# A change to a kernel

A Trainium2 kernel in Tile. Each change is traced through the code before it is run; then its result is given, and at the end why.

## The inputs

From the reference program:

~~~python
kernel_name = 'mk_seq_preln_d1_jaxref_r4_86b858'
def setup_inputs(seed: int=0):
    np.random.seed(seed)
    _w = jnp.asarray
    def _L0_attn_setup():
        import math
        import jax, jax.numpy as jnp
        import numpy as np
        N_EMBD = 256
        N_HEAD = 16
        HEAD_DIM = N_EMBD // N_HEAD
        def alibi_slopes(n_heads):
            start = 2.0 ** (-2.0 ** (-(math.log2(n_heads) - 3)))
            return np.array([start * start ** i for i in range(n_heads)], dtype=np.float32)
        key = jax.random.key(seed)
        k1, k2, k3 = jax.random.split(key, 3)
        B, T, C = (2, 512, N_EMBD)
        x = jax.random.normal(k1, (B, T, C), dtype=jnp.float32)
        w_attn = jax.random.normal(k2, (3 * C, C), dtype=jnp.float32) * (1.0 / math.sqrt(C))
        w_proj = jax.random.normal(k3, (C, C), dtype=jnp.float32) * (1.0 / math.sqrt(C))
        return {'x': x, 'w_attn': w_attn, 'w_proj': w_proj}
    _L0_attn_in = _L0_attn_setup()
    def _L0_ffn_setup():
        import jax, jax.numpy as jnp
        import numpy as np
        H = 16
        E = 8
        EPS = 1e-05
        def _layernorm(x, g, b):
            mu = jnp.mean(x, axis=-1, keepdims=True)
            var = jnp.mean(jnp.square(x - mu), axis=-1, keepdims=True)
            return (x - mu) * jax.lax.rsqrt(var + EPS) * g + b
        key = jax.random.key(seed)
        T, B, C = (256, 8, 256)
        ks = jax.random.split(key, 12)
        s = 0.02
        return {'x': jax.random.normal(ks[0], (T, B, C), jnp.float32), 'in_proj_w': jax.random.normal(ks[1], (3 * C, C), jnp.float32) * s, 'in_proj_b': jnp.zeros((3 * C,), jnp.float32), 'out_w': jax.random.normal(ks[2], (C, C), jnp.float32) * s, 'out_b': jnp.zeros((C,), jnp.float32), 'ln1_g': jnp.ones((C,), jnp.float32), 'ln1_b': jnp.zeros((C,), jnp.float32), 'router_w': jax.random.normal(ks[3], (E, C), jnp.float32) * s, 'router_b': jnp.zeros((E,), jnp.float32), 'w1': jax.random.normal(ks[4], (E, C, C), jnp.float32) * s, 'b1': jnp.zeros((E, C), jnp.float32), 'w2': jax.random.normal(ks[5], (E, C, C), jnp.float32) * s, 'b2': jnp.zeros((E, C), jnp.float32), 'ln2_g': jnp.ones((C,), jnp.float32), 'ln2_b': jnp.zeros((C,), jnp.float32)}
    _L0_ffn_in = _L0_ffn_setup()
    _d = {'L0_attn_x': _L0_attn_in['x'], 'L0_attn_w_attn': _L0_attn_in['w_attn'], 'L0_attn_w_proj': _L0_attn_in['w_proj'], 'L0_ffn_in_proj_w': _L0_ffn_in['in_proj_w'], 'L0_ffn_in_proj_b': _L0_ffn_in['in_proj_b'], 'L0_ffn_out_w': _L0_ffn_in['out_w'], 'L0_ffn_out_b': _L0_ffn_in['out_b'], 'L0_ffn_ln1_g': _L0_ffn_in['ln1_g'], 'L0_ffn_ln1_b': _L0_ffn_in['ln1_b'], 'L0_ffn_router_w': _L0_ffn_in['router_w'], 'L0_ffn_router_b': _L0_ffn_in['router_b'], 'L0_ffn_w1': _L0_ffn_in['w1'], 'L0_ffn_b1': _L0_ffn_in['b1'], 'L0_ffn_w2': _L0_ffn_in['w2'], 'L0_ffn_b2': _L0_ffn_in['b2'], 'L0_ffn_ln2_g': _L0_ffn_in['ln2_g'], 'L0_ffn_ln2_b': _L0_ffn_in['ln2_b']}
    _x0 = _d['L0_attn_x']
    _d['L0_attn_x'] = jax.random.normal(jax.random.fold_in(jax.random.key(seed), 1), (4, 1024, 256), dtype=_x0.dtype)
    del _x0
    return _d
~~~

## The kernel

This version passes the check below.

~~~python
import math
from contextlib import ExitStack
import concourse.bass as bass
import concourse.tile as tile
from concourse import mybir
from concourse._compat import with_exitstack
F32 = mybir.dt.float32
BF16 = mybir.dt.bfloat16
AF = mybir.ActivationFunctionType
ALU = mybir.AluOpType
AX = mybir.AxisListType
PSUM = bass.MemoryType.PSUM
P = 128
B, T, C = 4, 1024, 256
H, D, E = 16, 16, 8
S = 32
G = H // 4
NT = T // P
CC = C // P
QC = 512
EPS = 1e-5
MASKED = -1e30
EXP_ZERO = -126 * math.log(2.0)
IDENT, MASK_Q, MASK_K, K_ROWS, SLOPES, Q_ROW, IOTA, EARLIER = (
    0, P, 2 * P, 3 * P, 3 * P + T, 3 * P + T + G, 3 * P + T + G + 1, 3 * P + T + G + 1 + E,
)
N_CONST = EARLIER + E * E
B_IN, B_OUT, G1, B1, G2, B2, RB = 0, 3 * C, 4 * C, 5 * C, 6 * C, 7 * C, 8 * C
N_ROWS = 8 * C + E
@with_exitstack
def tile_layer(ctx: ExitStack, tc: tile.TileContext, x, wq, wk, wv, wp, w_in, w_out, w_r,
               w1, b1, w2, b2, rows, consts, pick, out):
    nc = tc.nc
    pool = lambda name, bufs, **k: tc.tile_pool(name=name, bufs=bufs, **k)
    keep = ctx.enter_context(pool("keep", 1))
    small = ctx.enter_context(pool("small", 4))
    con = keep.tile([P, N_CONST], F32, tag="con", name="con")
    xs = [keep.tile([P, NT, C], F32, tag=f"x{b}", name=f"x{b}") for b in range(B)]
    x_in = lambda b: x[b].rearrange("(n p) c -> p n c", p=P)
    half = NT // 2
    nc.sync.dma_start(xs[0][:, :half], x_in(0)[:, :half])
    nc.scalar.dma_start(con, consts)
    nc.sync.dma_start(xs[0][:, half:], x_in(0)[:, half:])
    first = ExitStack()
    pad = first.enter_context(pool("pad", 1))
    def load(name, src, shape, engine=nc.sync, into=keep):
        t = into.tile(shape, F32, tag=name, name=name)
        engine.dma_start(t, src)
        return t
    wq_sb = load("wq", wq, [P, CC, G * P], nc.scalar, pad)
    wk_sb = load("wk", wk, [P, CC, G * P], nc.scalar, pad)
    wv_sb = load("wv", wv, [P, CC, C], nc.scalar, pad)
    for b in range(1, B):
        nc.sync.dma_start(xs[b], x_in(b))
    wp_sb = load("wp", wp, [P, CC, C], into=pad)
    w_in_sb = load("w_in", w_in, [P, CC, 3 * C])
    w_out_sb = load("w_out", w_out, [P, CC, C])
    w_r_sb = load("w_r", w_r, [P, CC, E])
    b1_sb = load("b1", b1, [P, E * CC])
    b2_sb = load("b2", b2, [E, C])
    pick_sb = load("pick", pick, [E, E * P])
    row_sb = load("rows", rows.partition_broadcast(P), [P, N_ROWS])
    ident = con[:, IDENT:IDENT + P]
    bf = keep.tile([P, 3 * P], BF16, tag="bf", name="bf")
    nc.vector.tensor_copy(bf, con[:, IDENT:IDENT + 3 * P])
    ident_bf, mask_q, mask_k = (bf[:, i * P:(i + 1) * P] for i in range(3))
    k_rows = con[:, K_ROWS:K_ROWS + T]
    pick_bf = keep.tile([E, E * P], BF16, tag="pick_bf", name="pick_bf")
    nc.vector.tensor_copy(pick_bf, pick_sb)
    eps = keep.tile([P, 1], F32, tag="eps", name="eps")
    nc.gpsimd.memset(eps, EPS)
    def row(at, n=C):
        return row_sb[:, at:at + n]
    def normalised(dst, src, n, name):
        stats = small.tile([P, NT, 6], F32, tag="stats", name=f"stats_{name}")
        mv = small.tile([P, NT, 2], F32, tag="mv", name=f"mv_{name}")
        rstd = small.tile([P, NT], F32, tag="rstd", name=f"rstd_{name}")
        for i in range(n):
            nc.vector.bn_stats(stats[:, i], src(i))
            nc.vector.bn_aggr(mv[:, i], stats[:, i])
        nc.scalar.activation(rstd[:, :n], mv[:, :n, 1], AF.Sqrt, bias=eps)
        nc.vector.reciprocal(rstd[:, :n], rstd[:, :n])
        for i in range(n):
            nc.vector.tensor_scalar(
                dst(i), src(i), mv[:, i, 0:1], rstd[:, i:i + 1], ALU.subtract, ALU.mult
            )
    def flipped(dst, src, psum, tag, name, copy):
        for cc in range(CC):
            pt = psum.tile([P, QC], F32, tag=tag, name=f"{name}_{cc}")
            for i in range(4):
                nc.tensor.transpose(
                    pt[:, i * P:(i + 1) * P], src[:, i, cc * P:(cc + 1) * P], ident
                )
            copy(dst[:, cc], pt)
    with first as part:
        act = part.enter_context(pool("act", 2))
        heads = part.enter_context(pool("heads", 3))
        probs = part.enter_context(pool("probs", 4))
        ps_s = part.enter_context(pool("ps_s", 3, space=PSUM))
        ps_v = part.enter_context(pool("ps_v", 1, space=PSUM))
        ps_m = part.enter_context(pool("ps_m", 1, space=PSUM))
        values, lowest = [], []
        for n in range(2):
            v = pad.tile([P, NT, H, S], F32, tag=f"v{n}", name=f"v{n}")
            nc.gpsimd.memset(v, 0.0)
            nc.gpsimd.memset(v[:, :, :, D:D + 1], 1.0)
            values.append(v)
            m = pad.tile([P, NT, P], F32, tag=f"low{n}", name=f"low{n}")
            nc.gpsimd.memset(m, 0.0)
            lowest.append(m)
        turned, ready = {}, {}
        def prepare(b):
            xt = act.tile([P, CC, T], F32, tag="xt", name=f"xt_{b}")
            turned[b] = xt
            for hf in range(2):
                xn = act.tile([P, half, C], F32, tag="xn", name=f"xn_{b}_{hf}")
                normalised(
                    lambda i: xn[:, i], lambda i: xs[b][:, hf * half + i], half, f"{b}_{hf}"
                )
                yield
                flipped(
                    xt[:, :, hf * QC:(hf + 1) * QC], xn, ps_m, "m", f"xtp_{b}_{hf}",
                    nc.vector.tensor_copy,
                )
                yield
            for i in range(NT):
                pm = ps_m.tile([P, QC], F32, tag="m", name=f"vp_{b}_{i}")
                for cc in range(CC):
                    nc.tensor.matmul(
                        pm[:, :C], xt[:, cc, i * P:(i + 1) * P], wv_sb[:, cc],
                        start=cc == 0, stop=cc == CC - 1,
                    )
                nc.scalar.copy(
                    values[b % 2][:, i, :, 0:D],
                    pm[:, :C].rearrange("p (h d) -> p h d", d=D),
                )
                if i % 2:
                    yield
        def largest(b, g):
            name = f"{b}_{g}"
            xt = turned[b]
            qt = heads.tile([P, T], F32, tag="q", name=f"q_{name}")
            kt = heads.tile([P, T], F32, tag="k", name=f"k_{name}")
            for hf in range(T // QC):
                at = slice(hf * QC, (hf + 1) * QC)
                for w, t in ((wq_sb, qt), (wk_sb, kt)):
                    pm = ps_m.tile([P, QC], F32, tag="m", name=f"qkp_{name}")
                    for cc in range(CC):
                        nc.tensor.matmul(
                            pm, w[:, cc, g * P:(g + 1) * P], xt[:, cc, at],
                            start=cc == 0, stop=cc == CC - 1,
                        )
                    if t is qt:
                        nc.vector.tensor_scalar(
                            qt[:, at], pm, 1.0 / math.sqrt(D), con[:, Q_ROW:Q_ROW + 1],
                            ALU.mult, ALU.add,
                        )
                    else:
                        nc.vector.scalar_tensor_tensor(
                            kt[:, at], k_rows[:, at], con[:, SLOPES + g:SLOPES + g + 1], pm,
                            ALU.mult, ALU.add,
                        )
                    yield
            part_low = small.tile([P, 2, NT, 4], F32, tag="part_low", name=f"low_{name}")
            nc.gpsimd.memset(part_low[:, 1, :half], 3e38)
            for i in range(NT):
                for c in range(i // half + 1):
                    own = c == i // half
                    width = (i % half + 1) * P if own else QC
                    for pair in range(2):
                        ps = ps_s.tile([P, 2, QC], F32, tag="s", name=f"sq_{name}")
                        for j in range(2):
                            r = slice((2 * pair + j) * S, (2 * pair + j + 1) * S)
                            nc.tensor.matmul(
                                ps[:, j, :width], qt[r, i * P:(i + 1) * P],
                                kt[r, c * QC:c * QC + width], start=True, stop=not own,
                            )
                        for j in range(2 if own else 0):
                            nc.tensor.matmul(
                                ps[:, j, width - P:width], ident_bf, mask_q,
                                start=False, stop=True,
                            )
                        nc.vector.tensor_reduce(
                            part_low[:, c, i, 2 * pair:2 * pair + 2], ps[:, :, :width],
                            AX.X, ALU.max, negate=True,
                        )
                        yield
            m = lowest[g % 2]
            nc.vector.tensor_tensor(
                m.rearrange("p i (j s) -> p i j s", s=S)[:, :, :, D + 1],
                part_low[:, 0], part_low[:, 1], ALU.min,
            )
            for hf in range(2):
                pm = ps_m.tile([P, QC], F32, tag="m", name=f"mp_{name}")
                for i in range(half):
                    nc.tensor.transpose(
                        pm[:, i * P:(i + 1) * P], m[:, hf * half + i], ident
                    )
                at = slice(hf * QC, (hf + 1) * QC)
                nc.vector.tensor_tensor(qt[:, at], qt[:, at], pm, ALU.add)
                yield
            ready[b, g] = qt, kt
        def attend(b, g, ys):
            qt, kt = ready.pop((b, g))
            vt = values[b % 2]
            name = f"{b}_{g}"
            for c in range(T // QC):
                n_k = half * (c + 1)
                pv = ps_v.tile([P, QC], F32, tag="v", name=f"pv_{name}")
                def weigh(kb, off, pair, pt):
                    for j in range(2):
                        h = 2 * pair + j
                        nc.tensor.matmul(
                            pv[h * S:(h + 1) * S, off:], vt[:, kb, 4 * g + h], pt[:, j, off:],
                            start=kb == 0, stop=kb == n_k - 1,
                        )
                waiting = []
                for kb in range(n_k):
                    own = kb >= half * c
                    off = (kb - half * c) * P if own else 0
                    for pair in range(2):
                        ps = ps_s.tile([P, 2, QC], F32, tag="s", name=f"sk_{name}")
                        for j in range(2):
                            r = slice((2 * pair + j) * S, (2 * pair + j + 1) * S)
                            nc.tensor.matmul(
                                ps[:, j, off:], kt[r, kb * P:(kb + 1) * P],
                                qt[r, c * QC + off:(c + 1) * QC], start=True, stop=not own,
                            )
                        for j in range(2 if own else 0):
                            nc.tensor.matmul(
                                ps[:, j, off:off + P], ident_bf, mask_k, start=False, stop=True
                            )
                        pt = probs.tile([P, 2, QC], F32, tag="p", name=f"p_{name}")
                        nc.scalar.activation(pt[:, :, off:], ps[:, :, off:], AF.Exp)
                        waiting.append((kb, off, pair, pt))
                        if len(waiting) > 2:
                            weigh(*waiting.pop(0))
                    yield
                for w in waiting:
                    weigh(*w)
                yt = act.tile([P, QC], F32, tag="yt", name=f"yt_{name}")
                nc.scalar.copy(yt, pv)
                pm = ps_m.tile([P, 4, 4, S], F32, tag="m", name=f"yp_{name}")
                for i in range(4):
                    nc.tensor.transpose(
                        pm[:, i].rearrange("p j s -> p (j s)"), yt[:, i * P:(i + 1) * P], ident
                    )
                share = small.tile([P, 4, 4], F32, tag="share", name=f"share_{name}")
                nc.vector.reciprocal(share, pm[:, :, :, D])
                nc.vector.tensor_tensor(
                    ys[c][:, :, g * 4 * D:(g + 1) * 4 * D].rearrange(
                        "p i (j d) -> p i j d", d=D
                    ),
                    pm[:, :, :, 0:D],
                    share.unsqueeze(3).to_broadcast([P, 4, 4, D]),
                    ALU.mult,
                )
                yield
        def project(b, ys):
            for c in range(T // QC):
                yc = act.tile([P, CC, QC], F32, tag="yc", name=f"yc_{b}_{c}", bufs=1)
                flipped(yc, ys[c], ps_m, "m", f"ycp_{b}_{c}", nc.vector.tensor_copy)
                for i in range(half):
                    pm = ps_m.tile([P, QC], F32, tag="m", name=f"op_{b}_{c}")
                    for cc in range(CC):
                        nc.tensor.matmul(
                            pm[:, :C], yc[:, cc, i * P:(i + 1) * P], wp_sb[:, cc],
                            start=cc == 0, stop=cc == CC - 1,
                        )
                    at = xs[b][:, c * half + i]
                    nc.vector.tensor_tensor(at, at, pm[:, :C], ALU.add)
        def ahead(b, g):
            if b < B:
                if g == 0:
                    yield from prepare(b)
                yield from largest(b, g)
        def steps(gen, n):
            for _ in range(n):
                if next(gen, gen) is gen:
                    return
        steps(ahead(0, 0), 1000)
        for b in range(B):
            ys = [
                act.tile([P, half, C], F32, tag="ys", name=f"ys_{b}_{c}", bufs=3)
                for c in range(T // QC)
            ]
            for g in range(G):
                nxt = ahead(b + (g + 1) // G, (g + 1) % G)
                for _ in attend(b, g, ys):
                    steps(nxt, 3)
                steps(nxt, 1000)
            project(b, ys)
    with ExitStack() as part:
        wts = part.enter_context(pool("wts", 1))
        act = part.enter_context(pool("fact", 2))
        ps_q = part.enter_context(pool("ps_q", 1, space=PSUM))
        ps_t = part.enter_context(pool("ps_t", 2, space=PSUM))
        ps_h = part.enter_context(pool("ps_h", 2, space=PSUM))
        ps_o = part.enter_context(pool("ps_o", 1, space=PSUM))
        w1_sb = wts.tile([P, E, CC, C], F32, tag="w1", name="w1")
        w2_sb = wts.tile([P, E, CC, C], F32, tag="w2", name="w2")
        for e in range(0, E, 4):
            nc.sync.dma_start(w1_sb[:, e:e + 4], w1[:, e:e + 4])
        for e in range(0, E, 4):
            nc.sync.dma_start(w2_sb[:, e:e + 4], w2[:, e:e + 4])
        def wide(a):
            return a.unsqueeze(1).to_broadcast([P, B] + list(a.shape)[1:])
        state = [dict() for _ in range(NT)]
        def front(i):
            st = state[i]
            u = act.tile([P, B, C], F32, tag="u", name=f"u_{i}", bufs=1)
            normalised(lambda t: u[:, t], lambda t: xs[t][:, i], B, f"u_{i}")
            ut = act.tile([P, CC, QC], F32, tag="ut", name=f"ut_{i}")
            flipped(ut, u, ps_t, "t", f"utp_{i}", nc.scalar.copy)
            nc.gpsimd.tensor_tensor(u, u, wide(row(B_OUT)), ALU.add)
            qkv = act.tile([P, B, 3 * C], F32, tag="qkv", name=f"qkv_{i}", bufs=1)
            for t in range(B):
                pq = ps_q.tile([P, 2 * QC], F32, tag="q", name=f"qkvp_{i}_{t}")
                for lo, hi in ((0, QC), (QC, 3 * C)):
                    for cc in range(CC):
                        nc.tensor.matmul(
                            pq[:, lo:hi], ut[:, cc, t * P:(t + 1) * P], w_in_sb[:, cc, lo:hi],
                            start=cc == 0, stop=cc == CC - 1,
                        )
                nc.vector.tensor_tensor(qkv[:, t], pq[:, :3 * C], row(B_IN, 3 * C), ALU.add)
            yield
            sc = act.tile([P, B, B, H], F32, tag="sc", name=f"sc_{i}")
            for t in range(B):
                pr = act.tile([P, B, C], F32, tag="pr", name=f"pr_{i}_{t}")
                nc.gpsimd.tensor_tensor(pr, wide(qkv[:, t, 0:C]), qkv[:, :, C:2 * C], ALU.mult)
                nc.vector.tensor_reduce(
                    sc[:, t], pr.rearrange("p s (h d) -> p s h d", d=D), AX.X, ALU.add
                )
            over_s = lambda a: a.rearrange("p t s h -> p t h s")
            top = small.tile([P, B, H], F32, tag="top", name=f"top_{i}")
            each_s = lambda a: a.unsqueeze(2).to_broadcast([P, B, B, H])
            nc.vector.tensor_reduce(top, over_s(sc), AX.X, ALU.max)
            nc.vector.tensor_tensor(sc, sc, each_s(top), ALU.subtract)
            nc.scalar.activation(sc, sc, AF.Exp, scale=1.0 / math.sqrt(D))
            tot = small.tile([P, B, H], F32, tag="tot", name=f"tot_{i}")
            nc.vector.tensor_reduce(tot, over_s(sc), AX.X, ALU.add)
            nc.vector.reciprocal(tot, tot)
            nc.vector.tensor_tensor(sc, sc, each_s(tot), ALU.mult)
            ctx_ = act.tile([P, B, C], F32, tag="ctx", name=f"ctx_{i}", bufs=1)
            for t in range(B):
                pr = act.tile([P, B, C], F32, tag="pr", name=f"pv_{i}_{t}")
                nc.gpsimd.tensor_tensor(
                    pr.rearrange("p s (h d) -> p s h d", d=D),
                    qkv[:, :, 2 * C:3 * C].rearrange("p s (h d) -> p s h d", d=D),
                    sc[:, t].unsqueeze(3).to_broadcast([P, B, H, D]),
                    ALU.mult,
                )
                nc.vector.tensor_reduce(
                    ctx_[:, t], pr.rearrange("p s c -> p c s"), AX.X, ALU.add
                )
            yield
            ct = act.tile([P, CC, QC], F32, tag="ut", name=f"ct_{i}")
            flipped(ct, ctx_, ps_t, "t", f"ctp_{i}", nc.scalar.copy)
            for t in range(B):
                pm = ps_t.tile([P, QC], F32, tag="t", name=f"ao_{i}_{t}")
                for cc in range(CC):
                    nc.tensor.matmul(
                        pm[:, :C], ct[:, cc, t * P:(t + 1) * P], w_out_sb[:, cc],
                        start=cc == 0, stop=cc == CC - 1,
                    )
                nc.vector.tensor_tensor(u[:, t], u[:, t], pm[:, :C], ALU.add)
            h = act.tile([P, B, C], F32, tag="h", name=f"h_{i}")
            normalised(lambda t: h[:, t], lambda t: u[:, t], B, f"h_{i}")
            nc.gpsimd.tensor_tensor(h, h, wide(row(G1)), ALU.mult)
            nc.gpsimd.tensor_tensor(h, h, wide(row(B1)), ALU.add)
            yield
            ht = act.tile([P, CC, QC], F32, tag="ht", name=f"ht_{i}")
            flipped(ht, h, ps_t, "t", f"htp_{i}", nc.scalar.copy)
            pm = ps_t.tile([P, QC], F32, tag="t", name=f"rp_{i}")
            for t in range(B):
                for cc in range(CC):
                    nc.tensor.matmul(
                        pm[:, t * E:(t + 1) * E], ht[:, cc, t * P:(t + 1) * P], w_r_sb[:, cc],
                        start=cc == 0, stop=cc == CC - 1,
                    )
            key = small.tile([P, B, E], F32, tag="key", name=f"key_{i}")
            best = small.tile([P, B], F32, tag="best", name=f"best_{i}")
            each_e = lambda a: a.unsqueeze(2).to_broadcast([P, B, E])
            nc.vector.tensor_tensor(
                key, pm[:, :B * E].rearrange("p (t e) -> p t e", e=E), wide(row(RB, E)), ALU.add
            )
            nc.vector.tensor_reduce(best, key, AX.X, ALU.max)
            nc.vector.tensor_tensor(key, key, each_e(best), ALU.subtract)
            nc.vector.tensor_scalar_max(key, key, EXP_ZERO)
            before = act.tile([P, B, E, E], F32, tag="before", name=f"before_{i}", bufs=1)
            equal = act.tile([P, B, E, E], F32, tag="equal", name=f"equal_{i}", bufs=1)
            other = key.unsqueeze(2).to_broadcast([P, B, E, E])
            own = key.unsqueeze(3).to_broadcast([P, B, E, E])
            nc.vector.tensor_tensor(before, other, own, ALU.is_gt)
            nc.vector.tensor_tensor(equal, other, own, ALU.is_equal)
            flat = lambda a: a.rearrange("p t e f -> p t (e f)")
            nc.vector.tensor_tensor(
                flat(equal), flat(equal), wide(con[:, EARLIER:EARLIER + E * E]), ALU.mult
            )
            nc.vector.tensor_tensor(before, before, equal, ALU.add)
            rank = small.tile([P, B, E], F32, tag="rank", name=f"rank_{i}")
            nc.vector.tensor_reduce(rank, before, AX.X, ALU.add)
            iota = wide(con[:, IOTA:IOTA + E])
            nc.vector.tensor_scalar(rank, rank, 1.5, None, ALU.is_lt)
            nc.vector.tensor_tensor(rank, rank, iota, ALU.mult)
            nc.vector.tensor_reduce(best, rank, AX.X, ALU.max)
            hot = small.tile([P, B, E], BF16, tag="hot", name=f"hot_{i}")
            nc.vector.tensor_tensor(hot, iota, each_e(best), ALU.is_equal)
            pm = ps_t.tile([P, QC], F32, tag="t", name=f"hp_{i}")
            for t in range(B):
                nc.tensor.matmul(
                    pm[0:E, t * P:(t + 1) * P], hot[:, t], ident_bf, start=True, stop=True
                )
            hot_t = act.tile([E, QC], F32, tag="hot_t", name=f"hot_t_{i}")
            hot_bf = act.tile([E, QC], BF16, tag="hot_bf", name=f"hot_bf_{i}")
            nc.scalar.copy(hot_t, pm[0:E, :])
            nc.scalar.copy(hot_bf, pm[0:E, :])
            st.update(h=h, ht=ht, hot_t=hot_t, hot_bf=hot_bf)
            yield
        def experts(i):
            st = state[i]
            ht, hot_bf = st["ht"], st["hot_bf"]
            st["he"] = []
            for e in range(E):
                pb = ps_t.tile([P, QC], F32, tag="t", name=f"pick_{i}_{e}")
                nc.tensor.matmul(
                    pb, pick_bf[:, e * P:(e + 1) * P], hot_bf, start=True, stop=True
                )
                he = act.tile([P, CC, QC], F32, tag="he", name=f"he_{i}_{e}", bufs=E)
                for fc in range(CC):
                    ph = ps_h.tile([P, QC], F32, tag="h", name=f"hid_{i}_{e}_{fc}")
                    for cc in range(CC):
                        nc.tensor.matmul(
                            ph, w1_sb[:, e, cc, fc * P:(fc + 1) * P], ht[:, cc],
                            start=cc == 0, stop=cc == CC - 1,
                        )
                    ge = act.tile([P, QC], F32, tag="ge", name=f"ge_{i}_{e}_{fc}", bufs=3)
                    at = e * CC + fc
                    nc.scalar.activation(ge, ph, AF.Gelu, bias=b1_sb[:, at:at + 1])
                    nc.vector.tensor_tensor(he[:, fc], ge, pb, ALU.mult)
                st["he"].append(he)
                yield
            h = st["h"]
            for t in range(B):
                po = ps_o.tile([P, QC], F32, tag="o", name=f"moe_{i}_{t}")
                for e in range(E):
                    for fc in range(CC):
                        nc.tensor.matmul(
                            po[:, :C], st["he"][e][:, fc, t * P:(t + 1) * P], w2_sb[:, e, fc],
                            start=e == 0 and fc == 0, stop=False,
                        )
                nc.tensor.matmul(
                    po[:, :C], st["hot_t"][:, t * P:(t + 1) * P], b2_sb, start=False, stop=True
                )
                nc.vector.tensor_tensor(h[:, t], h[:, t], po[:, :C], ALU.add)
                yield
            o = act.tile([P, B, C], F32, tag="o", name=f"o_{i}", bufs=1)
            normalised(lambda t: o[:, t], lambda t: h[:, t], B, f"o_{i}")
            nc.gpsimd.tensor_tensor(o, o, wide(row(G2)), ALU.mult)
            nc.gpsimd.tensor_tensor(o, o, wide(row(B2)), ALU.add)
            for t in range(B):
                nc.gpsimd.tensor_tensor(o[:, t], o[:, t], xs[t][:, i], ALU.add)
            nc.sync.dma_start(
                out.rearrange("t (i p) c -> i p t c", p=P)[i], o
            )
            st.clear()
        for _ in front(0):
            pass
        for i in range(NT):
            nxt = front(i + 1) if i + 1 < NT else iter(())
            for n, _ in enumerate(experts(i)):
                if n % 3 == 0:
                    next(nxt, None)
            for _ in nxt:
                pass
def _constants():
    import numpy as np
    start = 2.0 ** (-2.0 ** (-(math.log2(H) - 3)))
    slopes = np.array([start * start ** i for i in range(H)], dtype=np.float32)
    p = np.arange(P)
    con = np.zeros((P, N_CONST), np.float32)
    con[:, IDENT:IDENT + P] = np.eye(P)
    later = p[None, :] > p[:, None]
    con[:, MASK_Q:MASK_Q + P] = np.where(later, MASKED, 0.0)
    con[:, MASK_K:MASK_K + P] = np.where(later.T, MASKED, 0.0)
    con[:, K_ROWS:K_ROWS + T] = np.arange(T) - T // 2
    con[p % S == D + 1, K_ROWS:K_ROWS + T] = 1.0
    for h in range(H):
        con[h % 4 * S + D, SLOPES + h // 4] = slopes[h]
    con[p % S == D + 1, SLOPES:SLOPES + G] = 1.0
    con[p % S == D, Q_ROW] = 1.0
    con[:, IOTA:IOTA + E] = 1 + np.arange(E)
    con[:, EARLIER:EARLIER + E * E] = np.tril(np.ones((E, E)), -1).ravel()
    pick = np.repeat(np.eye(E, dtype=np.float32), P, axis=1)
    return con, pick
def kernel(**inputs):
    import numpy as np
    import concourse.bacc as bacc
    from concourse.bass_utils import run_bass_kernel_spmd
    a = {k: np.asarray(v) for k, v in inputs.items()}
    def turned(w):
        return w.T.reshape(CC, P, -1).transpose(1, 0, 2)
    def slotted(w):
        wide = np.zeros((H, S, C), w.dtype)
        wide[:, :D] = w.reshape(H, D, C)
        return turned(wide.reshape(H * S, C))
    w_attn = a["L0_attn_w_attn"]
    con, pick = _constants()
    arrays = {
        "x": a["L0_attn_x"],
        "wq": slotted(w_attn[:C]),
        "wk": slotted(w_attn[C:2 * C]),
        "wv": turned(w_attn[2 * C:]),
        "wp": turned(a["L0_attn_w_proj"]),
        "w_in": turned(a["L0_ffn_in_proj_w"]),
        "w_out": turned(a["L0_ffn_out_w"]),
        "w_r": turned(a["L0_ffn_router_w"]),
        "w1": np.stack([turned(w) for w in a["L0_ffn_w1"]], 1),
        "b1": a["L0_ffn_b1"].reshape(E * CC, P).T,
        "w2": np.stack([turned(w) for w in a["L0_ffn_w2"]], 1),
        "b2": a["L0_ffn_b2"],
        "rows": np.concatenate([
            a["L0_ffn_" + k]
            for k in ("in_proj_b", "out_b", "ln1_g", "ln1_b", "ln2_g", "ln2_b", "router_b")
        ]),
        "consts": con,
        "pick": pick,
    }
    arrays = {f"in_{k}_dram": np.ascontiguousarray(v) for k, v in arrays.items()}
    nc = bacc.Bacc("TRN2", target_bir_lowering=False, num_devices=1)
    args = [
        nc.dram_tensor(k, v.shape, mybir.dt.from_np(v.dtype), kind="ExternalInput").ap()
        for k, v in arrays.items()
    ]
    args.append(nc.dram_tensor("out_0_dram", (B, T, C), F32, kind="ExternalOutput").ap())
    with tile.TileContext(nc) as tc:
        tile_layer(tc, *args)
    r = run_bass_kernel_spmd(nc, [arrays], core_ids=[0])
    return r.results[0]["out_0_dram"]
~~~

## The check

Each version is built for the chip and then run in the instruction-level simulator with its race detector on. The run must end, and the outputs must be finite and agree with the reference within bounds. A version can fail by a data race, a semaphore race, a deadlock, NaN or inf, wrong values, a read of memory that it has not written, or a refusal by the build. The simulator fills memory that was never written with NaN and refuses most reads of bytes that still belong to an earlier tile. Tile gives a tile its slot at its first write; tiles of one tag take their slots in the order in which the code first writes them, while other ready work may be reordered; a deadlock over slots is found when the kernel is built.

## Change 1, to the kernel above

~~~diff
--- before.py
+++ after.py
@@ -6,6 +6,7 @@
 from concourse._compat import with_exitstack
 F32 = mybir.dt.float32
 BF16 = mybir.dt.bfloat16
+I32 = mybir.dt.int32
 AF = mybir.ActivationFunctionType
 ALU = mybir.AluOpType
 AX = mybir.AxisListType
@@ -20,6 +21,11 @@
 QC = 512
 EPS = 1e-5
 MASKED = -1e30
+ROWS = B * T
+ROW = 2 * C + 4
+N_FULL = ROWS // P
+N_TILES = N_FULL + E - 1
+NOWHERE = float(1 << 20)
 EXP_ZERO = -126 * math.log(2.0)
 IDENT, MASK_Q, MASK_K, K_ROWS, SLOPES, Q_ROW, IOTA, EARLIER = (
     0, P, 2 * P, 3 * P, 3 * P + T, 3 * P + T + G, 3 * P + T + G + 1, 3 * P + T + G + 1 + E,
@@ -56,17 +62,13 @@
     w_in_sb = load("w_in", w_in, [P, CC, 3 * C])
     w_out_sb = load("w_out", w_out, [P, CC, C])
     w_r_sb = load("w_r", w_r, [P, CC, E])
-    b1_sb = load("b1", b1, [P, E * CC])
     b2_sb = load("b2", b2, [E, C])
-    pick_sb = load("pick", pick, [E, E * P])
     row_sb = load("rows", rows.partition_broadcast(P), [P, N_ROWS])
     ident = con[:, IDENT:IDENT + P]
     bf = keep.tile([P, 3 * P], BF16, tag="bf", name="bf")
     nc.vector.tensor_copy(bf, con[:, IDENT:IDENT + 3 * P])
     ident_bf, mask_q, mask_k = (bf[:, i * P:(i + 1) * P] for i in range(3))
     k_rows = con[:, K_ROWS:K_ROWS + T]
-    pick_bf = keep.tile([E, E * P], BF16, tag="pick_bf", name="pick_bf")
-    nc.vector.tensor_copy(pick_bf, pick_sb)
     eps = keep.tile([P, 1], F32, tag="eps", name="eps")
     nc.gpsimd.memset(eps, EPS)
     def row(at, n=C):
@@ -305,15 +307,76 @@
             nc.sync.dma_start(w2_sb[:, e:e + 4], w2[:, e:e + 4])
         def wide(a):
             return a.unsqueeze(1).to_broadcast([P, B] + list(a.shape)[1:])
-        state = [dict() for _ in range(NT)]
+        w1_flat = w1_sb.rearrange("p e c f -> p (e c f)")
+        w2_flat = w2_sb.rearrange("p e c f -> p (e c f)")
+        def const(name, shape, dtype=F32):
+            return wts.tile(shape, dtype, tag=name, name=name)
+        def numbered(name, shape, pattern, up=0, base=0, dtype=F32):
+            n = const(name + "_i", shape, I32)
+            nc.gpsimd.iota(n, pattern=pattern, base=base, channel_multiplier=up)
+            if dtype is I32:
+                return n
+            t = const(name, shape, dtype)
+            nc.vector.tensor_copy(t, n)
+            return t
+        own_p = numbered("own_p", [P, 1], [[0, 1]], up=1)
+        numbers = numbered("numbers", [P, N_TILES], [[1, N_TILES]])
+        firsts = numbered("firsts", [P, N_FULL], [[P, N_FULL]])
+        iota0 = numbered("iota0", [P, E], [[1, E]])
+        region = numbered("region", [P, E], [[ROWS, E]])
+        token = numbered("token", [P, B], [[T, B]], up=1)
+        lower = const("lower", [P, P], BF16)
+        nc.vector.tensor_scalar(lower, con[:, MASK_Q:MASK_Q + P], -1.0, None, ALU.is_lt)
+        ones_bf = const("ones_bf", [P, P], BF16)
+        nc.vector.memset(ones_bf, 1.0)
+        one_e = const("one_e", [P, E])
+        nc.vector.memset(one_e, 1.0)
+        minus_half = const("minus_half", [P, 1])
+        nc.vector.memset(minus_half, -0.5)
+        so_far = const("so_far", [P, E], BF16)
+        nc.vector.memset(so_far, 0.0)
+        own_e = const("own_e", [P, 1])
+        mod_i = const("mod_i", [P, 1], I32)
+        nc.gpsimd.iota(mod_i, pattern=[[0, 1]], base=0, channel_multiplier=1)
+        nc.vector.tensor_single_scalar(mod_i, mod_i, E - 1, op=ALU.bitwise_and)
+        nc.vector.tensor_copy(own_e, mod_i)
+        def in_three(name, src):
+            three = const(name, [3 * E, C], BF16)
+            rest = const(name + "_rest", [E, C])
+            nc.vector.tensor_copy(rest, src)
+            for k in range(3):
+                piece = const(f"{name}_{k}", [E, C], BF16)
+                nc.vector.tensor_copy(piece, rest)
+                nc.sync.dma_start(three[k * E:(k + 1) * E], piece)
+                if k < 2:
+                    nc.vector.tensor_tensor(rest, rest, piece, ALU.subtract)
+            return three
+        b1_rows = const("b1_rows", [E, C])
+        nc.sync.dma_start(
+            b1_rows.rearrange("e (c p) -> e c p", p=P), b1.rearrange("p (e c) -> e c p", c=CC)
+        )
+        b1_bf = in_three("b1_bf", b1_rows)
+        b2_bf = in_three("b2_bf", b2_sb)
+        dram = part.enter_context(pool("dram", 1, space=bass.MemoryType.DRAM))
+        routed = dram.tile([E * ROWS, ROW], F32, tag="routed", name="routed")
+        given = []
+        for n in range(4):
+            t = const(f"given{n}", [P, ROW])
+            nc.gpsimd.memset(t, 0.0)
+            given.append(t)
         def front(i):
-            st = state[i]
-            u = act.tile([P, B, C], F32, tag="u", name=f"u_{i}", bufs=1)
+            row_ = act.tile([P, B, ROW], F32, tag="row", name=f"row_{i}")
+            for t in range(B):
+                nc.gpsimd.tensor_tensor(
+                    row_[:, t, C:2 * C], xs[t][:, i], row(B2), ALU.add
+                )
+            nc.gpsimd.tensor_scalar_add(row_[:, :, 2 * C], token, float(i * P))
+            u = act.tile([P, B, C], F32, tag="u", name=f"u_{i}")
             normalised(lambda t: u[:, t], lambda t: xs[t][:, i], B, f"u_{i}")
             ut = act.tile([P, CC, QC], F32, tag="ut", name=f"ut_{i}")
             flipped(ut, u, ps_t, "t", f"utp_{i}", nc.scalar.copy)
             nc.gpsimd.tensor_tensor(u, u, wide(row(B_OUT)), ALU.add)
-            qkv = act.tile([P, B, 3 * C], F32, tag="qkv", name=f"qkv_{i}", bufs=1)
+            qkv = act.tile([P, B, 3 * C], F32, tag="qkv", name=f"qkv_{i}")
             for t in range(B):
                 pq = ps_q.tile([P, 2 * QC], F32, tag="q", name=f"qkvp_{i}_{t}")
                 for lo, hi in ((0, QC), (QC, 3 * C)):
@@ -364,7 +427,7 @@
                         start=cc == 0, stop=cc == CC - 1,
                     )
                 nc.vector.tensor_tensor(u[:, t], u[:, t], pm[:, :C], ALU.add)
-            h = act.tile([P, B, C], F32, tag="h", name=f"h_{i}")
+            h = row_[:, :, 0:C]
             normalised(lambda t: h[:, t], lambda t: u[:, t], B, f"h_{i}")
             nc.gpsimd.tensor_tensor(h, h, wide(row(G1)), ALU.mult)
             nc.gpsimd.tensor_tensor(h, h, wide(row(B1)), ALU.add)
@@ -406,73 +469,149 @@
             nc.vector.tensor_reduce(best, rank, AX.X, ALU.max)
             hot = small.tile([P, B, E], BF16, tag="hot", name=f"hot_{i}")
             nc.vector.tensor_tensor(hot, iota, each_e(best), ALU.is_equal)
-            pm = ps_t.tile([P, QC], F32, tag="t", name=f"hp_{i}")
+            pm = ps_t.tile([P, QC], F32, tag="t", name=f"place_{i}")
+            place = pm[:, :B * E].rearrange("p (t e) -> p t e", e=E)
+            nc.tensor.matmul(place, lower, hot, start=True, stop=False)
+            for t in range(B - 1):
+                nc.tensor.matmul(
+                    place[:, t + 1:], ones_bf,
+                    hot[:, t:t + 1].to_broadcast([P, B - 1 - t, E]),
+                    start=False, stop=False,
+                )
+            nc.tensor.matmul(
+                place, ones_bf, so_far.unsqueeze(1).to_broadcast([P, B, E]),
+                start=False, stop=True,
+            )
+            nc.vector.tensor_tensor(rank, place, wide(region), ALU.add)
+            nc.vector.tensor_tensor(rank, rank, hot, ALU.mult)
+            to = small.tile([P, B], I32, tag="to", name=f"to_{i}")
+            with nc.allow_low_precision(reason="whole numbers below 2**24"):
+                nc.vector.tensor_reduce(to, rank, AX.X, ALU.add)
+            here = small.tile([P, E], F32, tag="here", name=f"here_{i}")
+            nc.vector.tensor_reduce(
+                here, hot.rearrange("p t e -> p e t"), AX.X, ALU.add
+            )
+            nc.vector.tensor_tensor(so_far, so_far, here, ALU.add)
             for t in range(B):
-                nc.tensor.matmul(
-                    pm[0:E, t * P:(t + 1) * P], hot[:, t], ident_bf, start=True, stop=True
-                )
-            hot_t = act.tile([E, QC], F32, tag="hot_t", name=f"hot_t_{i}")
-            hot_bf = act.tile([E, QC], BF16, tag="hot_bf", name=f"hot_bf_{i}")
-            nc.scalar.copy(hot_t, pm[0:E, :])
-            nc.scalar.copy(hot_bf, pm[0:E, :])
-            st.update(h=h, ht=ht, hot_t=hot_t, hot_bf=hot_bf)
+                nc.gpsimd.indirect_dma_start(
+                    out=routed[:, :],
+                    out_offset=bass.IndirectOffsetOnAxis(ap=to[:, t:t + 1], axis=0),
+                    in_=row_[:, t, :], in_offset=None,
+                )
             yield
-        def experts(i):
-            st = state[i]
-            ht, hot_bf = st["ht"], st["hot_bf"]
-            st["he"] = []
-            for e in range(E):
-                pb = ps_t.tile([P, QC], F32, tag="t", name=f"pick_{i}_{e}")
-                nc.tensor.matmul(
-                    pb, pick_bf[:, e * P:(e + 1) * P], hot_bf, start=True, stop=True
-                )
-                he = act.tile([P, CC, QC], F32, tag="he", name=f"he_{i}_{e}", bufs=E)
-                for fc in range(CC):
-                    ph = ps_h.tile([P, QC], F32, tag="h", name=f"hid_{i}_{e}_{fc}")
-                    for cc in range(CC):
-                        nc.tensor.matmul(
-                            ph, w1_sb[:, e, cc, fc * P:(fc + 1) * P], ht[:, cc],
-                            start=cc == 0, stop=cc == CC - 1,
-                        )
-                    ge = act.tile([P, QC], F32, tag="ge", name=f"ge_{i}_{e}_{fc}", bufs=3)
-                    at = e * CC + fc
-                    nc.scalar.activation(ge, ph, AF.Gelu, bias=b1_sb[:, at:at + 1])
-                    nc.vector.tensor_tensor(he[:, fc], ge, pb, ALU.mult)
-                st["he"].append(he)
-                yield
-            h = st["h"]
-            for t in range(B):
-                po = ps_o.tile([P, QC], F32, tag="o", name=f"moe_{i}_{t}")
-                for e in range(E):
-                    for fc in range(CC):
-                        nc.tensor.matmul(
-                            po[:, :C], st["he"][e][:, fc, t * P:(t + 1) * P], w2_sb[:, e, fc],
-                            start=e == 0 and fc == 0, stop=False,
-                        )
-                nc.tensor.matmul(
-                    po[:, :C], st["hot_t"][:, t * P:(t + 1) * P], b2_sb, start=False, stop=True
-                )
-                nc.vector.tensor_tensor(h[:, t], h[:, t], po[:, :C], ALU.add)
-                yield
-            o = act.tile([P, B, C], F32, tag="o", name=f"o_{i}", bufs=1)
-            normalised(lambda t: o[:, t], lambda t: h[:, t], B, f"o_{i}")
-            nc.gpsimd.tensor_tensor(o, o, wide(row(G2)), ALU.mult)
-            nc.gpsimd.tensor_tensor(o, o, wide(row(B2)), ALU.add)
-            for t in range(B):
-                nc.gpsimd.tensor_tensor(o[:, t], o[:, t], xs[t][:, i], ALU.add)
-            nc.sync.dma_start(
-                out.rearrange("t (i p) c -> i p t c", p=P)[i], o
-            )
-            st.clear()
-        for _ in front(0):
-            pass
-        for i in range(NT):
-            nxt = front(i + 1) if i + 1 < NT else iter(())
-            for n, _ in enumerate(experts(i)):
-                if n % 3 == 0:
-                    next(nxt, None)
-            for _ in nxt:
-                pass
+        running = []
+        todo = list(range(NT))
+        while todo or running:
+            if todo and len(running) < 2:
+                running.append(front(todo.pop(0)))
+            for g in list(running):
+                if next(g, g) is g:
+                    running.remove(g)
+        tab = part.enter_context(pool("tab", 1))
+        pm = ps_t.tile([P, QC], F32, tag="t", name="counts")
+        nc.tensor.matmul(pm[:, :E], ones_bf, so_far, start=True, stop=True)
+        def table(name, shape, dtype=F32):
+            return tab.tile(shape, dtype, tag=name, name=name)
+        count = table("count", [P, E])
+        nc.vector.tensor_copy(count, pm[:, :E])
+        full = table("full", [P, E, N_FULL])
+        nc.vector.tensor_tensor(
+            full, count.unsqueeze(2).to_broadcast([P, E, N_FULL]),
+            firsts.unsqueeze(1).to_broadcast([P, E, N_FULL]), ALU.is_gt,
+        )
+        tiles = table("tiles", [P, E])
+        nc.vector.tensor_reduce(tiles, full, AX.X, ALU.add)
+        ends = table("ends", [P, E])
+        nc.vector.tensor_tensor_scan(ends, one_e, tiles, 0.0, ALU.mult, ALU.add)
+        past = table("past", [P, N_TILES, E])
+        over_e = lambda a: a.unsqueeze(1).to_broadcast([P, N_TILES, E])
+        over_j = lambda a: a.unsqueeze(2).to_broadcast([P, N_TILES, E])
+        nc.vector.tensor_tensor(past, over_j(numbers), over_e(ends), ALU.is_ge)
+        whose = table("whose", [P, N_TILES])
+        nc.vector.tensor_reduce(whose, past, AX.X, ALU.add)
+        nc.vector.tensor_tensor(past, past, over_e(tiles), ALU.mult)
+        begin = table("begin", [P, N_TILES])
+        nc.vector.tensor_reduce(begin, past, AX.X, ALU.add)
+        nc.vector.tensor_tensor(past, over_j(whose), over_e(iota0), ALU.is_equal)
+        sel = table("sel", [P, N_TILES, E])
+        nc.vector.tensor_tensor(sel, past, over_e(count), ALU.mult)
+        left = table("left", [P, N_TILES])
+        nc.vector.tensor_reduce(left, sel, AX.X, ALU.add)
+        inside = table("inside", [P, N_TILES])
+        nc.vector.tensor_tensor(inside, numbers, begin, ALU.subtract)
+        nc.vector.tensor_scalar(
+            inside, inside, float(P), own_p, ALU.mult, ALU.add
+        )
+        none = table("none", [P, N_TILES])
+        nc.vector.tensor_tensor(none, inside, left, ALU.is_ge)
+        nc.vector.tensor_scalar(none, none, NOWHERE, None, ALU.mult)
+        nc.vector.tensor_tensor(inside, inside, none, ALU.add)
+        nc.vector.tensor_scalar_min(whose, whose, float(E - 1))
+        source = table("source", [P, N_TILES], I32)
+        nc.vector.scalar_tensor_tensor(
+            source, whose, float(ROWS), inside, ALU.mult, ALU.add
+        )
+        at_w = table("at_w", [P, N_TILES], I32)
+        nc.vector.tensor_scalar(at_w, whose, float(CC * C), None, ALU.mult)
+        chosen = table("chosen", [P, N_TILES], F32)
+        nc.vector.tensor_scalar(chosen, whose, own_e, None, ALU.is_equal)
+        for j in range(N_TILES):
+            hx = given[j % len(given)]
+            nc.gpsimd.indirect_dma_start(
+                out=hx, out_offset=None, in_=routed[:, :],
+                in_offset=bass.IndirectOffsetOnAxis(ap=source[:, j:j + 1], axis=0),
+                bounds_check=E * ROWS - 1, oob_is_err=False,
+            )
+            at = nc.values_load(
+                at_w[0:1, j:j + 1], engines=[mybir.EngineType.PE], min_val=0,
+                max_val=(E - 1) * CC * C,
+                skip_runtime_bounds_check_because="whose is 0 to E - 1",
+            )
+            sel_j = act.tile([3 * E, P], BF16, tag="sel_j", name=f"sel_{j}")
+            nc.vector.tensor_copy(sel_j, chosen[:3 * E, j:j + 1].to_broadcast([3 * E, P]))
+            def turn(src, name):
+                pt = ps_q.tile([P, CC, P], F32, tag="q", name=f"{name}p_{j}")
+                for cc in range(CC):
+                    nc.tensor.transpose(pt[:, cc], src[:, cc * P:(cc + 1) * P], ident)
+                t = act.tile([P, CC, P], F32, tag=name, name=f"{name}_{j}")
+                nc.scalar.copy(t, pt)
+                return t
+            def layer(src, w, b, ps, name):
+                po = ps.tile([P, QC], F32, tag=name[0], name=f"{name}_{j}")
+                for cc in range(CC):
+                    nc.tensor.matmul(
+                        po[:, :C], src[:, cc], w[:, bass.ds(at + cc * C, C)],
+                        start=cc == 0, stop=False,
+                    )
+                nc.tensor.matmul(po[:, :C], sel_j, b, start=False, stop=True)
+                return po[:, :C]
+            ph = layer(turn(hx[:, :C], "mt"), w1_flat, b1_bf, ps_h, "hid")
+            ge = act.tile([P, C], F32, tag="ge", name=f"ge_{j}")
+            nc.scalar.activation(ge, ph, AF.Gelu)
+            po = layer(turn(ge, "gt"), w2_flat, b2_bf, ps_o, "oe")
+            v = act.tile([P, C], F32, tag="v", name=f"v_{j}")
+            nc.vector.tensor_tensor(v, hx[:, :C], po, ALU.add)
+            stats = small.tile([P, 6], F32, tag="stats_v", name=f"stats_v_{j}")
+            mv = small.tile([P, 2], F32, tag="mv_v", name=f"mv_v_{j}")
+            rstd = small.tile([P, 1], F32, tag="rstd_v", name=f"rstd_v_{j}")
+            nc.vector.bn_stats(stats, v)
+            nc.vector.bn_aggr(mv, stats)
+            nc.vector.tensor_scalar(rstd, mv[:, 1:2], EPS, None, ALU.add)
+            nc.gpsimd.tensor_tensor(rstd, rstd, minus_half, ALU.pow)
+            o = act.tile([P, C], F32, tag="o", name=f"o_{j}")
+            nc.vector.scalar_tensor_tensor(
+                o, v, mv[:, 0:1], row(G2), ALU.subtract, ALU.mult
+            )
+            nc.vector.scalar_tensor_tensor(
+                o, o, rstd, hx[:, C:2 * C], ALU.mult, ALU.add
+            )
+            dest = small.tile([P, 1], I32, tag="dest", name=f"dest_{j}")
+            nc.vector.tensor_tensor(dest, hx[:, 2 * C:2 * C + 1], none[:, j:j + 1], ALU.add)
+            nc.gpsimd.indirect_dma_start(
+                out=out.rearrange("t n c -> (t n) c"),
+                out_offset=bass.IndirectOffsetOnAxis(ap=dest, axis=0),
+                in_=o, in_offset=None, bounds_check=B * T - 1, oob_is_err=False,
+            )
 def _constants():
     import numpy as np
     start = 2.0 ** (-2.0 ** (-(math.log2(H) - 3)))
~~~

### Trace

1. Hunks in order.
 - Constants: `I32`, `ROWS`=4096, `ROW`=516, `N_FULL`=32, `N_TILES`=39, `NOWHERE`=2^20.
 - Loads: the `b1`, `pick` and `pick_bf` tiles leave `keep`.
 - Setup: iota tables, `lower`, `ones_bf`, `so_far`, three-piece bf16 biases, DRAM tile `routed` [32768, 516], four zeroed `given` tiles [P, 516].
 - `front`: new tile `row_` [P, 4, 516], `u` and `qkv` go to two buffers, `h` becomes `row_[:, :, 0:C]`.
 - End of `front`: PSUM tag "t" holds `place`, then `to`, `here`, `so_far`, and four indirect scatters of `row_[:, t, :]`.
 - Driver: two `front` generators run at once.
 - Tail: pool `tab`, then 39 tiles of gather, two layers, norm and scatter.

2. SBUF in the second part, per partition, each tile rounded up to 32 bytes.
 - `keep`: 5952+32768+6144+2048+64+1024+8224+768+32 = 57024.
 - `small`: 1664×4 = 6656.
 - `wts`: 32768+832+672+1024+6144+8320 = 49760.
 - `fact`: row 16512, u 8192, ut 8192, qkv 24576, sc 2048, pr 8192, ctx 4096, ht 8192, before and equal 2048, sel_j 512, and mt, ge, gt, v, o 10240, which is 92800.
 - `tab`: 4896.
 - Sum 211136. The Trainium skill's SBUF page gives about 208 KiB usable, so about 1,700 bytes remain. It fits, narrowly.

3. PSUM: `ps_q` 2 banks, `ps_t` 2, `ps_h` 2, `ps_o` 1, seven of eight. The `turn` tile under "q" has 1 KiB inside the 4 KiB slot. `layer` uses `name[0]`, giving "h" and "o", as the pools expect.

4. Are the destinations unique? `lower[k, m]` is 1 for m > k, so the first matmul counts earlier partitions. For t=0 the ones matmul adds to `place[:, 1:]`, for t=2 to `place[:, 3:]`. `so_far` adds earlier tiles. Only the first matmul has `start=True`, and it covers all 32 columns, so the later ones add on set bits. `so_far` is at most 4×8=32 per partition, exact in bf16. Two fronts interleave, but the read and the update of `so_far` lie between the same two yields, so program order keeps i=0 before i=1. Places are distinct within each expert's 4096 rows.

5. The tables. Counts come from `ones_bf` times `so_far`. `tiles` is the ceiling of count/128, `ends` its running sum, at most 39. For j=0, `whose` counts the experts whose end is ≤ 0, skipping empty ones. For a j past the last tile, `whose`=8 matches no expert, `left`=0, `none`=2^20, then `whose` is clipped to 7. `source` then exceeds 32767 and the gather drops the row. A skipped row keeps zero or an older tile's row in `given`, and its `dest` exceeds 4095. At j=38 nothing differs.

6. Are the biases placed right? `own_e` is p & 7 and `chosen[:3 * E]` selects rows e, 8+e and 16+e; `in_three` fills the same rows by three DMAs. Each piece is written before its DMA and `rest` is reduced between. The strided source `p (e c) -> e c p` gives 2048 four-byte descriptors, slow but far below the 65,535 per engine that the DMA page of the Trainium skill sets.

7. Operands. The GpSimd compute ops read SBUF only, `row_`, `xs`, `rstd` and `minus_half` among them. The VectorE adds take one PSUM input. Bf16 bias matmuls pair bf16 with bf16 and accumulate in fp32. The int32 reduction stands inside `allow_low_precision`. The weight offset is at most 7×512, and adding 256+256 ends at 4096, the width of `w1_flat`.

8. Who writes `row_` before its scatter? Each partition has, for every t, 516 floats, columns 0 to 515.
 - `row_[:, t, C:2 * C]` gets columns 256 to 511 by the add with `B2`.
 - `row_[:, :, 2 * C]` gets column 512, the token number. The index is a single column.
 - `h = row_[:, :, 0:C]` gets columns 0 to 255 by `normalised` and the two affine ops.
 
 No line in `front` writes columns 513, 514 and 515.

9. Does the scatter read them? The source is `in_=row_[:, t, :]`, the whole of the last dimension, 516 floats or 2064 bytes per partition. For i=0, t=0 it takes bytes 2052 to 2063, twelve bytes unwritten under this tile; t=3 takes the same twelve at its own offset. The two slots of tag "row" never get them in any later round: i=7 writes the same column sets.

10. Could another write have filled them? `given` is cleared over all 516 columns, yet that is the gather's destination and a different tile. No memset names `row_`. The first part's pools used a large part of the same SBUF range, from 63680 bytes to about 202944, while `wts` ends near 113440, so with pools stacked in code order the `fact` tiles come to lie where `act`, `heads` or `probs` tiles were. The twelve bytes then still belong to an earlier tile; where none was written they hold NaN fill.

11. Would it matter that nothing uses them? Only columns 0 to 512 of `hx` are read: `hx[:, :C]`, `hx[:, C:2 * C]`, `hx[:, 2 * C:2 * C + 1]`. The values cannot spoil the output. The check, however, refuses the read itself, and the DMA performs it in the first `front`.

12. The remaining places. Scatters and gathers on `routed` name the whole DRAM tile, so Tile orders writes before reads. `given[j % 4]` is reused after four trips, with the readers of trip j-4 tracked. `at` is loaded to TensorE from `at_w`, which is written once. No semaphores are handwritten.

13. Forecast: the routing arithmetic, space and banks hold as traced. The scatter of `row_[:, t, :]` reads three columns that no line writes, on every schedule, already at tile 0, before any output exists. A refusal of that read is expected; a pass is possible only if the simulator counts a partly written tile as wholly owned.

Verdict before the run: it reads memory that it has not written, or goes out of bounds (chance of passing: 14 in 100).

### Result

The version read memory that it had not written, or went out of bounds.

~~~text
RuntimeError: Attempt to read data for sbuf tensor row_0_6976 (id: 610) accessed memory that's potentially conflicting with
  - low1_123 (line 110, id: 25)
~~~

## Trying a fix

Steps 8 to 10 found it. The refused tile, `row_0_6976`, is `row_` of `front(0)`; its columns 513 to 515 are the unwritten ones. The bytes belong to `low1_123` of `pad`, a pool that step 10 left out. A repair can write those columns before every scatter.

~~~diff
--- before.py
+++ after.py
@@ -371,4 +371,5 @@
                     row_[:, t, C:2 * C], xs[t][:, i], row(B2), ALU.add
                 )
+            nc.gpsimd.memset(row_[:, :, 2 * C + 1:], 0.0)
             nc.gpsimd.tensor_scalar_add(row_[:, :, 2 * C], token, float(i * P))
             u = act.tile([P, B, C], F32, tag="u", name=f"u_{i}")
~~~

The memset takes columns 513 to 515 for each of the four `t`, so with the three existing writes all 516 columns belong to `row_` before any scatter reads them. It runs in every `front` and adds no tile, so the space total stays. The risk lies behind the first refusal: no gather, register-held weight offset or output scatter has yet run, and indices above 2^20 rest on the bounds check. A pass is the likelier outcome. Chance of passing: 77 in 100.

The patched version passed the check.

The run confirms that columns 513 to 515 were the fault and shows none behind it; the patched version was not run on a chip. The memset cures the fault: every column the scatter reads is now written under `row_`. It gives up no part of the change and costs one more Pool instruction in each `front`. `ROW = 2 * C + 1` would drop the padding instead, untested here.

## Why change 1 failed

The rule, from the check's description: most reads of bytes that still belong to an earlier tile are refused; here the read was refused although the values are not used later. Before the change `h` was a tile of its own, `[P, B, C]`, written in full by `normalised`, and the output DMA read `o`, likewise written in full. No DMA read a padded row.

By the code a chip would likely take no harm from these bytes: they travel through `routed` into `hx`, where only columns 0 to 512 are used (not run).

The trace in hindsight. The forecast before the first run was right, and for the right cause. Steps 8 and 9 decided it by setting the columns written against the scatter's full width.

Step 10 is false for the bytes reported: "where `act`, `heads` or `probs` tiles were". The owner was a tile of `pad`. With the pools stacked in code order (likely; no addresses are printed), the 53248 bytes of `pad` run from 63680 to 116928 and so reach past the start of `fact` at 113440. For t = 0 of `row_0` the unwritten padding would be bytes 115492 to 115503, inside that range; those of later t lie above `pad`.

The SBUF total of 211136 recounts. The first result settles step 13's doubt: a partly written tile does not make its unwritten bytes readable. That run stopped before it could test the ordering in step 12 or the routing in steps 4 and 5. The patched version leaves both as they were and passed with the race detector on.

To carry over. When a tile is padded beyond the columns its code writes and a DMA then copies the whole row, list the written columns against the full width, because padding that nothing uses is still read.
